# A change to a kernel

A Trainium2 kernel in Tile for eight cores. Each change is traced through the code before it is run; then its result is given, and at the end why.

## The inputs

From the reference program:

~~~python
kernel_name = 'mk_adaln_d1_jaxref_r4_e501ff'
_drawn_inputs = setup_float32
def setup_float32(seed: int=0):
    np.random.seed(seed)
    _w = jnp.asarray
    def _L0_attn_setup():
        import jax, jax.numpy as jnp
        import numpy as np
        N_HEAD = 16
        key = jax.random.key(0)
        k1, k2, k3 = jax.random.split(key, 3)
        B, T, C = (4, 512, 512)
        x = jax.random.normal(k1, (B, T, C), dtype=jnp.float32)
        W_attn = jax.random.normal(k2, (3 * C, C), dtype=jnp.float32) * 0.02
        W_proj = jax.random.normal(k3, (C, C), dtype=jnp.float32) * 0.02
        return {'x': x, 'W_attn': W_attn, 'W_proj': W_proj}
    _L0_attn_in = _L0_attn_setup()
    def _L0_ffn_setup():
        import jax, jax.numpy as jnp
        import numpy as np
        B, P = (32, 64)
        DIMS = [512, 1024, 1024, 512]
        key = jax.random.key(0)
        ks = jax.random.split(key, 7)
        def lin(k, fan_out, fan_in):
            s = 1.0 / np.sqrt(fan_in)
            return jax.random.uniform(k, (fan_out, fan_in), jnp.float32, -s, s)
        return {'classifier_input': jax.random.normal(ks[0], (B, P, DIMS[0]), jnp.float32), 'W1': lin(ks[1], DIMS[1], DIMS[0]), 'b1': jax.random.uniform(ks[2], (DIMS[1],), jnp.float32, -0.02, 0.02), 'W2': lin(ks[3], DIMS[2], DIMS[1]), 'b2': jax.random.uniform(ks[4], (DIMS[2],), jnp.float32, -0.02, 0.02), 'W3': lin(ks[5], DIMS[3], DIMS[2]), 'b3': jax.random.uniform(ks[6], (DIMS[3],), jnp.float32, -0.02, 0.02)}
    _L0_ffn_in = _L0_ffn_setup()
    _L0_c = _w((lambda *s: np.random.randn(*s).astype(np.float32) * 0.05)(8, 512))
    _L0_wmod = _w((lambda *s: np.random.randn(*s).astype(np.float32) * 0.05)(512, 6 * 512) * 512 ** (-0.5))
    _d = {'L0_attn_x': _L0_attn_in['x'], 'L0_attn_W_attn': _L0_attn_in['W_attn'], 'L0_attn_W_proj': _L0_attn_in['W_proj'], 'L0_ffn_W1': _L0_ffn_in['W1'], 'L0_ffn_b1': _L0_ffn_in['b1'], 'L0_ffn_W2': _L0_ffn_in['W2'], 'L0_ffn_b2': _L0_ffn_in['b2'], 'L0_ffn_W3': _L0_ffn_in['W3'], 'L0_ffn_b3': _L0_ffn_in['b3'], 'L0_c': _L0_c, 'L0_wmod': _L0_wmod}
    _x0 = _d['L0_attn_x']
    _d['L0_attn_x'] = jax.random.normal(jax.random.fold_in(jax.random.key(0), 1), (8, 512, 512), dtype=_x0.dtype)
    del _x0
    return _d
def setup_float32(seed=0):
    import zlib
    import numpy as np
    out = dict(_drawn_inputs(seed))
    spreads = {}
    factors = {'L0_attn_W_attn': 8.0,
     'L0_attn_W_proj': 8.0,
     'L0_ffn_W1': 10.56,
     'L0_ffn_b1': 64.0,
     'L0_ffn_b2': 64.0,
     'L0_ffn_b3': 63.723,
     'L0_ffn_W2': 2.973}
    for name, (base, spread) in spreads.items():
        noise = np.random.default_rng([zlib.crc32(name.encode()), seed]).standard_normal(out[name].shape)
        drawn = base * np.exp(spread * noise) if base else spread * noise
        out[name] = jnp.asarray(drawn.astype(out[name].dtype))
    for name, factor in factors.items():
        out[name] = (out[name] * factor).astype(out[name].dtype)
    return out
def setup_inputs():
    return {k: jnp.asarray(v).astype(jnp.bfloat16) for k, v in setup_float32(0).items()}
~~~

## The kernel

This version passes the check below. Lines that stand in the diff are not repeated here, as marked.

~~~python
import concourse.bass as bass
import concourse.tile as tile
from concourse import mybir
from concourse.libnrt import PhysicalAddress, TRN2_NUM_CORES_PER_NODE
from concourse.replica_groups import (
    get_dma_mask_from_physical,
    logical_to_physical_core_id,
)
F32 = mybir.dt.float32
BF16 = mybir.dt.bfloat16
ALU = mybir.AluOpType
ACT = mybir.ActivationFunctionType
AX = mybir.AxisListType
ENG = mybir.EngineType
P = 128
# ... lines 16 to 28 stand in the diff
def input_shard_spec():
    return {
        "L0_attn_x": (BATCH, None, None),
# ... lines 32 to 90 stand in the diff
    phys0 = logical_to_physical_core_id(mine - rank, node)
    me = logical_to_physical_core_id(mine, node)
    target = PhysicalAddress.from_phys(phys0, node_id=node)
    mask = get_dma_mask_from_physical(me, phys0)
    return rank, target.pnc, target.rid, mask
def kernel(tc, ins, outs):
    nc = tc.nc
    x = ins["L0_attn_x"][0]
    c = ins["L0_c"]
    wat, wpr = ins["L0_attn_W_attn"], ins["L0_attn_W_proj"]
    w1, w2, w3 = ins["L0_ffn_W1"], ins["L0_ffn_W2"], ins["L0_ffn_W3"]
    b1, b2, b3 = ins["L0_ffn_b1"], ins["L0_ffn_b2"], ins["L0_ffn_b3"]
    wmod = ins["L0_wmod"]
    out = outs[0]
    V, S, G, T = nc.vector, nc.scalar, nc.gpsimd, nc.tensor
    from contextlib import ExitStack
# ... lines 107 to 114 stand in the diff
        S.dma_start(out=c_sb[:], in_=c[0, :].rearrange("(k p) -> p k", p=P))
        for i in range(4):
            nc.sync.dma_start(out=x_sb[:, i, :], in_=x[i * P:(i + 1) * P, :])
        wm = cp.tile([P, 4, 3072], BF16, name="wm")
        wmr = wmod.rearrange("(k p) j -> p k j", p=P)
        for j in (0, 512):
            nc.sync.dma_start(out=wm[:, :, j:j + 512], in_=wmr[:, :, j:j + 512])
        waT = cp.tile([P, 4, 1536], BF16, name="waT")
        wpT = cp.tile([P, 4, 512], BF16, name="wpT")
        w1T = cp.tile([P, 4, 1024], BF16, name="w1T")
        w2T = cp.tile([P, 8, 1024], BF16, name="w2T")
        w3T = cp.tile([P, 8, 512], BF16, name="w3T")
        for f0, f1 in ((0, 256), (512, 768), (1024, 1536), (256, 512), (768, 1024)):
            nc.sync.dma_start_transpose(out=waT[:, :, f0:f1], in_=wat[f0:f1, :])
        b_sb = cp.tile([20, P], BF16, name="b_sb")
        nc.sync.dma_start(out=b_sb[0:8, :], in_=b1.rearrange("(k p) -> k p", p=P))
        nc.sync.dma_start(out=b_sb[8:16, :], in_=b2.rearrange("(k p) -> k p", p=P))
        nc.sync.dma_start(out=b_sb[16:20, :], in_=b3.rearrange("(k p) -> k p", p=P))
        nc.sync.dma_start(out=wm[:, :, 1024:3072], in_=wmr[:, :, 1024:3072])
        nc.sync.dma_start_transpose(out=wpT[:], in_=wpr[:, :])
        for f in range(2):
            nc.sync.dma_start_transpose(
                out=w1T[:, :, f * 512:(f + 1) * 512], in_=w1[f * 512:(f + 1) * 512, :])
        for f in range(4):
            nc.sync.dma_start_transpose(
                out=w2T[:, :, f * 256:(f + 1) * 256], in_=w2[f * 256:(f + 1) * 256, :])
        for f in range(2):
            nc.sync.dma_start_transpose(
                out=w3T[:, :, f * 256:(f + 1) * 256], in_=w3[f * 256:(f + 1) * 256, :])
        ident = cp.tile([P, P], BF16, name="ident")
        G.memset(ident[:], 0.0)
        G.affine_select(out=ident[:], in_=ident[:], compare_op=ALU.not_equal, fill=1.0,
# ... lines 147 to 153 stand in the diff
        V.memset(eps[:], 1e-5)
        one = cp.tile([P, 1], F32, name="one")
        V.memset(one[:], 1.0)
        mhalf = cp.tile([P, 4], F32, name="mhalf")
# ... lines 158 to 168 stand in the diff
        S.activation(ca[:], ca[:], ACT.Ln, bias=one[:])
        th = wk.tile([P, 4], F32, name="th")
        V.scalar_tensor_tensor(out=th[:], in0=c_sb[:], scalar=0.0, in1=ca[:], op0=ALU.min, op1=ALU.subtract)
        S.activation(th[:], th[:], ACT.Exp)
        V.tensor_tensor(out=th[:], in0=th[:], in1=c_sb[:], op=ALU.mult)
        sc = cp.tile([P, 3, 4], BF16, name="sc")
        for q in range(3):
            V.tensor_copy(out=sc[:, q, :], in_=th[:])
            if q < 2:
# ... lines 178 to 184 stand in the diff
                             rhs=sc[:, :, k], start=(k == 0), stop=(k == 3))
            V.tensor_reduce(out=md[:, j0:j1], in_=mp[:], axis=AX.X, op=ALU.add)
        def layernorm(src, dst, w):
            n = len(src)
            st = wk.tile([P, n, 6], F32, name="st" + w)
            mv = wk.tile([P, n, 2], F32, name="mv" + w)
            for k in range(n):
                V.bn_stats(out=st[:, k, :], in_=src[k])
                V.bn_aggr(out=mv[:, k, :], in_=st[:, k, :])
            rs = wk.tile([P, n], F32, name="rs" + w)
            S.activation(rs[:], mv[:, :, 1], ACT.Ln, bias=eps[:])
            S.activation(rs[:], rs[:], ACT.Exp, scale=-0.5)
            for k in range(n):
                V.tensor_scalar(out=dst[k], in0=src[k], scalar1=mv[:, k, 0:1], scalar2=rs[:, k:k + 1],
                                op0=ALU.subtract, op1=ALU.mult)
        xn = cp.tile([P, 4, 512], BF16, name="xn")
        for i in (0, 2):
            layernorm([x_sb[:, i, :], x_sb[:, i + 1, :]], [xn[:, i, :], xn[:, i + 1, :]], "1")
        mod_cols(0, 8)
# ... lines 204 to 210 stand in the diff
                S.activation(h1T[:, ct, :], tp[:], ACT.Identity, bias=md[:, ct:ct + 1], scale=md[:, 4 + ct:5 + ct])
            else:
                V.tensor_scalar(out=h1T[:, ct, :], in0=tp[:], scalar1=md[:, 4 + ct:5 + ct],
                                scalar2=md[:, ct:ct + 1], op0=ALU.mult, op1=ALU.add)
        cm = cp.tile([P, 2, 544], BF16, name="cm")
        lN, lT = (cm[:, k, 0:512].rearrange("p (b q) -> p b q", b=4) for k in (0, 1))
        rN, rT = cm[:, 0, 512:544], cm[:, 1, 512:544]
        h = slice(0, 32)
        G.memset(cm[h], 0.0)
        G.affine_select(out=lN[h], in_=lN[h], compare_op=ALU.not_equal, fill=1.0,
                        base=-1, pattern=[[32, 4], [-1, P]], channel_multiplier=1)
        G.affine_select(out=lN[0:1], in_=lN[0:1], compare_op=ALU.is_ge, fill=1.0,
                        base=0, pattern=[[-32, 4], [1, P]], channel_multiplier=0)
        G.affine_select(out=rN[h], in_=rN[h], compare_op=ALU.is_gt, fill=-1e30,
                        base=0, pattern=[[-1, 32]], channel_multiplier=1)
        G.affine_select(out=lT[h], in_=lT[h], compare_op=ALU.not_equal, fill=1.0,
                        base=0, pattern=[[32, 4], [-1, P]], channel_multiplier=1)
        G.memset(lT[0:1], 0.0)
        G.affine_select(out=lT[0:1], in_=lT[0:1], compare_op=ALU.is_gt, fill=1.0,
                        base=32, pattern=[[32, 4], [-1, P]], channel_multiplier=0)
        G.affine_select(out=rT[h], in_=rT[h], compare_op=ALU.is_ge, fill=-1e30,
                        base=0, pattern=[[1, 32]], channel_multiplier=-1)
        G.memset(rT[0:1], -1e30)
        for r in range(1, 4):
            G.tensor_copy(out=cm[32 * r:32 * r + 32], in_=cm[h])
        sel4 = cp.tile([P, 4], BF16, name="sel4")
        G.memset(sel4[:], 0.0)
        for r in range(4):
            G.affine_select(out=sel4[:], in_=sel4[:], compare_op=ALU.not_equal, fill=-1.0,
                            base=-32 * r, pattern=[[-1, 4]], channel_multiplier=1)
        sel = cp.tile([P, 4, P], BF16, name="sel")
        G.tensor_copy(out=sel[:], in_=sel4[:, :, None].to_broadcast([P, 4, P]))
# ... lines 243 to 250 stand in the diff
            def run(eng):
                if eng == "ACT":
                    S.activation(dst, src[0], ACT.Copy)
                else:
                    V.tensor_copy(out=dst, in_=src[0])
            return run
        def by_row(eng, dst, src, scale):
            if eng == "ACT":
                S.activation(dst, src, ACT.Copy, scale=scale)
            else:
                V.tensor_scalar(out=dst, in0=src, scalar1=scale, scalar2=None, op0=ALU.mult)
        EVAC = {"ACT": 0.5, "DVE": 0.62}
        def qk(g, prio):
            out = []
# ... lines 265 to 286 stand in the diff
        gate = cp.tile([P, 12], F32, name="gate")
        def folds(prio):
            reduced = []
# ... lines 290 to 310 stand in the diff
                sg = wk.tile([P, 2, 4], F32, name="sg")
                V.tensor_scalar(out=ab[:], in0=md2, scalar1=-1.0, scalar2=0.25, op0=ALU.mult, op1=ALU.max)
                V.tensor_scalar(out=sg[:], in0=md2, scalar1=0.0, scalar2=2.0, op0=ALU.is_ge, op1=ALU.mult)
                V.tensor_tensor(out=ab[:], in0=ab[:], in1=md2, op=ALU.max)
                V.tensor_scalar(out=md[:, 16:20], in0=md[:, 16:20], scalar1=1.0, scalar2=None, op0=ALU.add)
                V.scalar_tensor_tensor(out=gate[:, 0:8].rearrange("p (a b) -> p a b", b=4), in0=sg[:], scalar=-1.0,
                                       in1=ab[:], op0=ALU.add, op1=ALU.mult)
                V.tensor_tensor(out=gate[:, 8:12], in0=gate[:, 4:8], in1=bT[:, 16:20], op=ALU.mult)
            gt = add("gates", prio, {"DVE": 0.85}, gates, reduced + [bt])
            rows = []
            for q in range(3):
                dgs, gp = [], []
                def diag(eng, q=q, dgs=dgs):
                    for ct in range(4):
                        dg = wk.tile([P, P], BF16, name="dg", bufs=12)
# ... lines 326 to 359 stand in the diff
            sq, mp, mT, sk, PT = {}, [], [], [], []
# ... lines 361 to 367 stand in the diff
                            k0 = i * P + 32 * b
                            T.matmul(sq[r][:, :, k0:k0 + 32], lhsT=lN[pr, b, :], rhs=rN[pr, None, :].to_broadcast([32, ng, 32]),
                                     start=(b == 0), stop=False, skip_group_check=True)
                    for gi in range(ng):
                        for r in rs:
                            pr = slice(32 * r, 32 * r + 32)
                            T.matmul(sq[r][:, gi, :], lhsT=QT[pr, g0 + gi, i * P:n * P], rhs=KT[pr, g0 + gi, 0:n * P],
# ... lines 375 to 398 stand in the diff
                        T.matmul(sk[r][:, :, i, 32 * b:32 * b + 32], lhsT=lT[pr, b, :],
                                 rhs=rT[pr, None, :].to_broadcast([32, ng, 32]),
                                 start=(b == 0), stop=False, skip_group_check=True)
                for gi in range(ng):
                    for j in range(n):
                        for r in range(4):
                            pr = slice(32 * r, 32 * r + 32)
                            T.matmul(sk[r][:, gi, j, :], lhsT=KT[pr, g0 + gi, j * P:(j + 1) * P],
                                     rhs=QT[pr, g0 + gi, i * P:n * P], start=False, stop=False, skip_group_check=True)
                for gi in range(ng):
                    for r in range(4):
# ... lines 410 to 426 stand in the diff
                                for r in range(4):
                                    h = (g0 + s0 + gi) * 4 + r
                                    lhsT = ones[:, 0:32] if kind else vsb[:, j, h * 32:(h + 1) * 32]
# ... lines 430 to 448 stand in the diff
            mv = wk.tile([P, 2], F32, name="mv2", bufs=4)
            ve = wk.tile([P, 1], F32, name="ve2", bufs=4)
            rs = wk.tile([P, 1], F32, name="rs2", bufs=4)
            xn2 = wk.tile([P, 512], BF16, name="xn2", bufs=4)
            h2 = wk.tile([P, 4, P], BF16, name="h2", bufs=4)
# ... lines 454 to 460 stand in the diff
                V.bn_stats(out=st[:], in_=x1[:])
# ... lines 462 to 473 stand in the diff
            xbj = add(f"xb{i}", prio + 5, {"POOL": 1.15}, lambda eng: G.tensor_tensor(
# ... lines 475 to 482 stand in the diff
                    fp = []
                    ms = []
# ... lines 485 to 526 stand in the diff
                    first = arm.logical % TRN2_NUM_CORES_PER_NODE
# ... lines 528 to 552 stand in the diff
~~~

## The check

Each version is built for the chip and then run in the instruction-level simulator with its race detector on. The run must end, and the outputs must be finite and agree with the reference within bounds. A version can fail by a data race, a semaphore race, a deadlock, NaN or inf, wrong values, a read of memory that it has not written, or a refusal by the build. The simulator fills memory that was never written with NaN and refuses most reads of bytes that still belong to an earlier tile. Tile gives a tile its slot at its first write; tiles of one tag take their slots in the order in which the code first writes them, while other ready work may be reordered; a deadlock over slots is found when the kernel is built.

## Change 1, to the kernel above

~~~diff
--- before.py
+++ after.py
@@ -16,13 +16,38 @@
 BATCH = ("core_a", "core_b", "hbm")
 NG = {0: 4, 1: 2, 2: 1, 3: 1}
 SCALE = float(32.0 ** -0.5)
-SBANKS = 6
 ORDER = (2, 0, 1, 3)
 SPLIT = ((0, 1, 2, 3),)
 VPRIO = 105
 FOLD = 360
 LEAD = 90
-LOOK = (2,)
+SEQ = """
+qk5 qk1 qk0 qke0:ACT qke5:DVE qke1:DVE S31.0 mx31.2 mx31.3 mx31.1 mx31.0 qk4 qke4:ACT qk3 qke3:ACT S10.0
+mx10.2 mx10.1 open mx10.0 mx10.3 qk7 bt btc qk6 qke7:ACT S23.0 mx23.0 mx23.3 mx23.2 mx23.1 mtp31 mT31:ACT
+mtp10 mT10:ACT qk2 S20.0 mx20.3 mx20.2 mx20.1 mx20.0 v2 qke2:ACT qke6:ACT S00.0 mx00.3 mx00.2 ve2:ACT mx00.0
+mod1 modr1 mtp23 mT23:ACT mod0 ST10 v1 ex10.1 modr0 mx00.1 gates diag0:DVE S33.0 mx33.2 ex10.0 mtp00 ex10.3
+ex10.2 ve1:ACT mx33.3 mx33.1 mx33.0 mT00:ACT v3 ve3:ACT gp0 gpe0:ACT wp1 ST00 ex00.0 wp0 ex00.1 S12.0 mx12.0
+mx12.2 mx12.3 ex00.2 mtp33 mT33:ACT mx12.1 ex00.3 v0 ve0:ACT mtp20 mT20:ACT ST33 ex33.3 wp3 wp2 ex33.2 S21.0
+mx21.2 ex33.0 mx21.0 AV10.0 ln10.0 mx21.3 mx21.1 er10.0 mu10.0 ex33.1 ST20 diag1:DVE ex20.2 S22.0 mx22.3
+mx22.2 ex20.3 ex20.0 mtp12 AV00.0 ex20.1 mx22.0 ln00.0 mT12:ACT AV00.2 ln00.2 er00.0 er00.2 mx22.1 AV20.0
+ln20.0 er20.0 ST12 ex12.2 ex12.3 mtp22 mu00.0 mu00.2 mT22:DVE mu20.0 gp1 ex12.0 gpe1:DVE S30.0 mtp21 mT21:ACT
+mx30.1 mx30.0 ex12.1 ST22 ex22.2 w33 ex22.1 ex22.0 mx30.3 mx30.2 S32.0 mx32.3 ex22.3 mx32.1 AV12.0 ln12.0
+er12.0 ST31 ex31.1 ex31.3 ex31.2 mx32.2 ex31.0 pj0 mx32.0 ST23 ex23.3 ex23.1 mtp32 mT32:ACT ex23.0 mu12.0 pj1
+x10 w37 ST21 bs0 pw0 ex23.2 ex21.2 ex21.1 AV22.0 ex21.3 sbr AV23.0 ln23.0 diag2:DVE ln22.0 x11 bs1 er23.0
+mu23.0 ST32 AV31.0 ex21.0 AV21.0 ex32.1 xn0 mtp30 ex32.2 b1mm tp0 er22.0 pw1 xn1 mu22.0 ln21.0 er21.0 mu21.0
+mT30:ACT ex32.0 tp1 w10:DVE w34 b1 ex32.3 pj2 w13:DVE w11:DVE ST30 h20:ACT ex30.1 w12:DVE h21:DVE ex30.2 f10.0
+f10.1 f10.2 f10.4 f11.0 x12 bs2 pw2 r10.0:ACT xn2 f10.3 r10.2:DVE f10.5 AV33.0 AV32.0 ex30.3 ex30.0 AV30.0 tp2
+ln32.0 er32.0 w35 ln31.0 er31.0 gp2 h22:ACT f10.6 w31 r10.4:DVE mu32.0 f11.1 ln30.0 f10.7 r10.6:ACT er30.0
+f12.4 w36 f12.5 f12.6 f12.7 mu30.0 r12.6:DVE ln33.0 er33.0 gpe2:DVE xb0 f12.0 f12.1 f12.2 f20.0 f12.3
+r12.2:ACT f20.1 r20.0:DVE f11.4 f11.5 r11.0:ACT f20.4 r12.0:ACT f11.6 f11.7 mu31.0 w30 w32 mu33.0 pj3 f11.2
+f11.3 r11.4:DVE r12.4:ACT f22.4 f22.0 f22.1 r22.0:ACT f22.2 f22.3 x13 bs3 pw3 xb3 xn3 f22.5 r11.2:ACT
+r22.4:DVE f22.6 tp3 f22.7 f20.2 f20.3 f20.5 f20.6 r22.2:ACT r11.6:DVE f21.4 r22.6:DVE f32.0.0 f32.2.0 f32.4.0
+f32.6.0 xb2 res2.0 send2.0 h23:ACT f13.0 f13.1 f13.2 f13.3 r13.2:ACT r20.4:DVE f20.7 xb1 r20.6:ACT f21.5 f21.0
+f21.1 r20.2:DVE f30.0.0 f30.2.0 f30.4.0 f30.6.0 res0.0 f21.6 f21.7 r21.6:ACT f21.2 r21.0:ACT f21.3 r21.2:ACT
+f13.4 f13.5 f13.6 f13.7 r21.4:DVE f31.0.0 f31.2.0 r13.4:ACT f31.4.0 r13.6:DVE f31.6.0 res1.0 r13.0:ACT send0.0
+send1.0 f23.0 f23.1 f23.2 f23.3 r23.0:ACT f23.4 f23.5 f23.6 r23.4:ACT f23.7 r23.6:DVE r23.2:ACT f33.0.0
+f33.2.0 f33.4.0 f33.6.0 res3.0 f33.0.256 send3.0 f33.2.256 f33.4.256 f33.6.256 res3.256 send3.256
+""".split()
 RELU = -300
 LN = -200
 TAIL = (500, 500, 500, 500)
@@ -32,59 +57,42 @@
         "L0_c": (BATCH, None),
     }
 class Plan:
-    CROSS, SAME = 0.2, 0.1
-    def __init__(self, slots):
-        self.free = {k: [0.0] * n for k, n in slots.items()}
-        self.left, self.jobs, self.log = [], [], []
-    def add(self, name, prio, cost, run, deps=(), mode=None, take=(), give=(), after=0.0):
+    CROSS, SAME, SWITCH = 0.2, 0.1, 0.11
+    def __init__(self, pools):
+        self.pools = pools
+        self.free = {b: 0.0 for b in range(len(pools))}
+        self.jobs = {}
+        self.banks = []
+    def add(self, name, prio, cost, run, deps=(), mode=None, take=0, give=(), after=0.0):
+        assert name not in self.jobs, name
         job = dict(name=name, prio=prio, cost=cost, run=run, deps=[d for d in deps if d], mode=mode,
-                   take=list(take), give=list(give), after=after, end=None, eng=None)
-        self.left.append(job)
+                   take=take, give=list(give), after=after, end=None, eng=None, banks=[])
+        self.jobs[name] = job
         return job
-    def start(self, job, eng, busy, mode):
-        t = max(busy[eng], job["after"])
-        for d in job["deps"]:
-            if d["end"] is None:
-                return None
-            lag = 0.0 if eng == d["eng"] == "PE" else self.SAME if eng == d["eng"] else self.CROSS
-            t = max(t, d["end"] + lag)
-        for pool in set(job["take"]):
-            n = job["take"].count(pool)
-            have = sorted(self.free[pool])
-            if len(have) < n:
-                return None
-            t = max(t, have[n - 1] + self.CROSS)
-        if eng == "PE" and job["mode"] != mode:
-            t = max(t, busy[eng] + 0.11)
-        return t
-    def trace(self):
+    def bank(self, shape, dtype, name):
+        return self.pools[self.banks.pop(0)].tile(shape, dtype, name=name, tag="b")
+    def trace(self, seq):
         busy, mode = {"PE": 0.0, "ACT": 0.0, "DVE": 0.0, "POOL": 0.0}, None
-        while self.left:
-            ready = []
-            for job in self.left:
-                best = None
-                for eng, cost in job["cost"].items():
-                    t = self.start(job, eng, busy, mode)
-                    if t is not None and (best is None or t + cost < best[0] + job["cost"][best[1]]):
-                        best = (t, eng)
-                if best:
-                    ready.append((best[0], best[1], job))
-            t0, eng, _ = min(ready, key=lambda r: (r[0], r[2]["prio"]))
-            t, eng, job = min((r for r in ready if r[1] == eng and r[0] <= t0 + 0.15),
-                              key=lambda r: (r[2]["prio"], r[0]))
-            self.left.remove(job)
-            for pool in job["take"]:
-                self.free[pool].sort()
-                self.free[pool].pop(0)
+        assert len(seq) == len(self.jobs)
+        for item in seq:
+            name, _, eng = item.partition(":")
+            job = self.jobs[name]
+            eng = eng or next(iter(job["cost"]))
+            t = max(busy[eng] + (self.SWITCH if eng == "PE" and job["mode"] != mode else 0.0), job["after"])
+            for d in job["deps"]:
+                t = max(t, d["end"] + (0.0 if eng == d["eng"] == "PE" else self.SAME if eng == d["eng"] else self.CROSS))
+            for _ in range(job["take"]):
+                b = min(self.free, key=lambda b: (self.free[b], b))
+                t = max(t, self.free.pop(b) + self.CROSS)
+                job["banks"].append(b)
             if eng == "PE":
                 mode = job["mode"]
             job["eng"], job["end"] = eng, t + job["cost"][eng]
             busy[eng] = job["end"]
-            for pool in job["give"]:
-                self.free[pool].append(job["end"])
-            self.log.append((t, job["end"], eng, job["name"]))
+            for d, k in job["give"]:
+                self.free[d["banks"][k]] = job["end"]
+            self.banks = list(job["banks"])
             job["run"](eng)
-        return max(busy.values())
 def rank0_route(arm):
     node, rank = arm.pa.node_id, arm.logical % 8
     mine = arm.logical % TRN2_NUM_CORES_PER_NODE
@@ -107,8 +115,7 @@
     with ExitStack() as ctx:
         cp = ctx.enter_context(tc.sbuf_pool(name="const", bufs=1))
         wk = ctx.enter_context(tc.sbuf_pool(name="work", bufs=2))
-        ps = ctx.enter_context(tc.psum_pool(name="ps", bufs=SBANKS))
-        pg = ctx.enter_context(tc.psum_pool(name="pg", bufs=8 - SBANKS))
+        banks = [ctx.enter_context(tc.psum_pool(name=f"bank{b}", bufs=1)) for b in range(8)]
         S.preload_act_table_set("natural_log_exp_and_others")
         x_sb = cp.tile([P, 4, 512], BF16, name="x_sb")
         c_sb = cp.tile([P, 4], BF16, name="c_sb")
@@ -147,7 +154,7 @@
                         base=0, pattern=[[-1, P]], channel_multiplier=1)
         zero = cp.tile([P, 512], BF16, name="zero")
         V.memset(zero[:], 0.0)
-        warm = ps.tile([P, 512], F32, name="warm", tag="s")
+        warm = banks[7].tile([P, 512], F32, name="warm", tag="b")
         for k in range(20):
             T.matmul(warm[:], lhsT=zero[:, 0:P], rhs=zero[:], start=True, stop=True)
         eps = cp.tile([P, 1], F32, name="eps")
@@ -158,11 +165,11 @@
         G.memset(mhalf[:], -0.5)
         ones = cp.tile([P, P], BF16, name="ones")
         V.memset(ones[:], 1.0)
-        M = []
+        M = {}
         for i in range(4):
-            m = cp.tile([P, P], BF16, name=f"M{i}")
-            V.memset(m[:], 0.0)
-            M.append(m)
+            for g0 in range(0, 4, NG[i]):
+                M[i, g0] = cp.tile([P, P], BF16, name=f"M{i}{g0}")
+                G.memset(M[i, g0][:], 0.0)
         ca = wk.tile([P, 4], F32, name="ca")
         S.activation(ca[:], c_sb[:], ACT.Abs)
         S.activation(ca[:], ca[:], ACT.Exp, scale=-1.0)
@@ -178,7 +185,7 @@
                 V.tensor_tensor(out=th[:], in0=th[:], in1=sc[:, q, :], op=ALU.subtract)
         md = cp.tile([P, 24], F32, name="md")
         def mod_cols(j0, j1):
-            mp = pg.tile([P, j1 - j0, 3], F32, name="mp", tag="g")
+            mp = banks[4].tile([P, j1 - j0, 3], F32, name="mp", tag="b")
             for j in range(j0, j1):
                 for k in range(4):
                     T.matmul(mp[:, j - j0, :], lhsT=wm[:, k, j * P:(j + 1) * P],
@@ -204,7 +211,7 @@
         V.tensor_scalar(out=md[:, 4:8], in0=md[:, 4:8], scalar1=1.0, scalar2=None, op0=ALU.add)
         h1T = cp.tile([P, 4, 512], BF16, name="h1T")
         for ct in range(4):
-            tp = ps.tile([P, 512], BF16, name="tp", tag="s")
+            tp = banks[ct].tile([P, 512], BF16, name="tp", tag="b")
             for i in range(4):
                 T.transpose(tp[:, i * P:(i + 1) * P], xn[:, i, ct * P:(ct + 1) * P], ident[:])
             if ct % 2:
@@ -243,8 +250,8 @@
         QT = cp.tile([P, 4, 512], BF16, name="QT")
         KT = cp.tile([P, 4, 512], BF16, name="KT")
         vsb = cp.tile([P, 4, 512], BF16, name="vsb")
-        plan = Plan({"s": SBANKS, "g": 8 - SBANKS})
-        add = plan.add
+        plan = Plan(banks)
+        add, bank = plan.add, plan.bank
         def cols(n):
             return n / 1950.0
         def copy(dst, src):
@@ -265,22 +272,22 @@
             for ft, dst, after in ((g, QT, 2.7 * (g > 1)), (4 + g, KT, 3.9 * (g > 1))):
                 qp = []
                 def mm(eng, ft=ft, qp=qp):
-                    qp.append(pg.tile([P, 512], F32, name="qp", tag="g")[:])
+                    qp.append(bank([P, 512], F32, name="qp")[:])
                     for ct in range(4):
                         T.matmul(qp[0], lhsT=waT[:, ct, ft * P:(ft + 1) * P], rhs=h1T[:, ct, :],
                                  start=(ct == 0), stop=(ct == 3))
-                m = add(f"qk{ft}", prio, {"PE": cols(2048)}, mm, take="g", after=after)
-                out.append(add(f"qke{ft}", prio, EVAC, copy(dst[:, g, :], qp), [m], give="g"))
+                m = add(f"qk{ft}", prio, {"PE": cols(2048)}, mm, take=1, after=after)
+                out.append(add(f"qke{ft}", prio, EVAC, copy(dst[:, g, :], qp), [m], give=[(m, 0)]))
             return out
         def vproj(i, prio):
             vp = []
             def mm(eng):
-                vp.append(pg.tile([P, 512], F32, name="vp", tag="g")[:])
+                vp.append(bank([P, 512], F32, name="vp")[:])
                 for ct in range(4):
                     T.matmul(vp[0], lhsT=h1T[:, ct, i * P:(i + 1) * P], rhs=waT[:, ct, 1024:1536],
                              start=(ct == 0), stop=(ct == 3))
-            m = add(f"v{i}", prio, {"PE": cols(2048)}, mm, take="g", after=1.5)
-            return add(f"ve{i}", prio, EVAC, copy(vsb[:, i, :], vp), [m], give="g")
+            m = add(f"v{i}", prio, {"PE": cols(2048)}, mm, take=1, after=1.5)
+            return add(f"ve{i}", prio, EVAC, copy(vsb[:, i, :], vp), [m], give=[(m, 0)])
         gb_sb = cp.tile([P, 3, 512], BF16, name="gb_sb")
         bT = cp.tile([P, 20], F32, name="bT")
         b1T = cp.tile([P, 8], F32, name="b1T")
@@ -290,21 +297,21 @@
             for half in (0, 1):
                 j0, mp = 8 + 8 * half, []
                 def mm(eng, j0=j0, mp=mp):
-                    mp.append(pg.tile([P, 8, 3], F32, name="mp", tag="g"))
+                    mp.append(bank([P, 8, 3], F32, name="mp"))
                     for j in range(8):
                         for k in range(4):
                             T.matmul(mp[0][:, j, :], lhsT=wm[:, k, (j0 + j) * P:(j0 + j + 1) * P],
                                      rhs=sc[:, :, k], start=(k == 0), stop=(k == 3))
                 def red(eng, j0=j0, mp=mp):
                     V.tensor_reduce(out=md[:, j0:j0 + 8], in_=mp[0][:], axis=AX.X, op=ALU.add)
-                m = add(f"mod{half}", prio, {"PE": 0.9}, mm, take="g", after=11.4)
-                reduced.append(add(f"modr{half}", prio, {"DVE": 0.1}, red, [m], give="g"))
+                m = add(f"mod{half}", prio, {"PE": 0.9}, mm, take=1, after=11.4)
+                reduced.append(add(f"modr{half}", prio, {"DVE": 0.1}, red, [m], give=[(m, 0)]))
             bp = []
             def biasT(eng):
-                bp.append(pg.tile([P, 20], BF16, name="bp", tag="g"))
+                bp.append(bank([P, 20], BF16, name="bp"))
                 T.transpose(bp[0][:], b_sb[:], ident[0:20, 0:20])
-            bt = add("bt", prio, {"PE": 0.05}, biasT, take="g", after=5.5)
-            bt = add("btc", prio, {"DVE": 0.1}, lambda eng: V.tensor_copy(out=bT[:], in_=bp[0][:]), [bt], give="g")
+            bt = add("bt", prio, {"PE": 0.05}, biasT, take=1, after=5.5)
+            bt = add("btc", prio, {"DVE": 0.1}, lambda eng: V.tensor_copy(out=bT[:], in_=bp[0][:]), [bt], give=[(bt, 0)])
             def gates(eng):
                 md2 = md[:, 8:24].rearrange("p (a b) -> p a b", b=4)[:, 0:4:3, :]
                 ab = wk.tile([P, 2, 4], F32, name="ab")
@@ -326,34 +333,33 @@
                         by_row(eng, dg[:], ident[:], gate[:, q * 4 + ct:q * 4 + ct + 1])
                         dgs.append(dg)
                 def spread(eng, dgs=dgs, gp=gp):
-                    gp.append(pg.tile([P, 512], F32, name="gp", tag="g")[:])
+                    gp.append(bank([P, 512], F32, name="gp")[:])
                     for ct in range(4):
                         T.matmul(gp[0][:, ct * P:(ct + 1) * P], lhsT=ones[:], rhs=dgs[ct][:], start=True, stop=True)
                 d = add(f"diag{q}", prio + q, {"DVE": 0.65, "ACT": 1.2}, diag, [gt])
-                m = add(f"gp{q}", prio + q, {"PE": cols(512)}, spread, [d], take="g")
-                rows.append(add(f"gpe{q}", prio + q, EVAC, copy(gb_sb[:, q, :], gp), [m], give="g"))
+                m = add(f"gp{q}", prio + q, {"PE": cols(512)}, spread, [d], take=1)
+                rows.append(add(f"gpe{q}", prio + q, EVAC, copy(gb_sb[:, q, :], gp), [m], give=[(m, 0)]))
             wps = [add(f"wp{c}", prio + 1, {"DVE": 0.35}, lambda eng, c=c: V.tensor_tensor(
                 out=wpT[:, c, :], in0=wpT[:, c, :], in1=gb_sb[:, 0, :], op=ALU.mult), [rows[0]], after=13.5)
                 for c in range(4)]
             b1p, sbr = [], wk.tile([P, 4], BF16, name="sbr")
             def b1mm(eng):
-                b1p.append(pg.tile([P, 8], F32, name="b1p", tag="g"))
+                b1p.append(bank([P, 8], F32, name="b1p"))
                 for ft in range(8):
                     for ct in range(4):
                         T.matmul(b1p[0][:, ft:ft + 1], lhsT=w1T[:, ct, ft * P:(ft + 1) * P], rhs=sbr[:, ct:ct + 1],
                                  start=(ct == 0), stop=(ct == 3))
             sb = add("sbr", prio + 1, {"DVE": 0.08}, lambda eng: V.tensor_copy(out=sbr[:], in_=md[:, 12:16]), reduced)
-            m = add("b1mm", prio + 2, {"PE": 0.9}, b1mm, [sb], take="g", after=17.5)
+            m = add("b1mm", prio + 2, {"PE": 0.9}, b1mm, [sb], take=1, after=17.5)
             b1 = add("b1", prio + 2, {"DVE": 0.1}, lambda eng: V.tensor_tensor(
-                out=b1T[:], in0=b1p[0][:], in1=bT[:, 0:8], op=ALU.add), [m, bt], give="g")
+                out=b1T[:], in0=b1p[0][:], in1=bT[:, 0:8], op=ALU.add), [m, bt], give=[(m, 0)])
             w1s = [add(f"w1{c}", prio + 3, {"DVE": 0.41, "ACT": 1.1}, lambda eng, c=c: by_row(
                 eng, w1T[:, c, :], w1T[:, c, :], md[:, 16 + c:17 + c]), [gt, m]) for c in range(4)]
             w3s = [add(f"w3{c}", prio + 3, {"POOL": 1.1}, lambda eng, c=c: G.tensor_tensor(
                 out=w3T[:, c, :], in0=w3T[:, c, :], in1=gb_sb[:, 1, :], op=ALU.mult), [rows[1]], after=31.0) for c in range(8)]
             return wps, rows, w1s + [b1], w3s
         aT = [cp.tile([P, 4, P], BF16, name=f"aT{i}") for i in range(4)]
-        st_jobs = []
-        def attention(i, g0, prio, qkdeps, vdeps):
+        def attention(i, g0, prio, qkdeps, vdeps, pt, ptdeps):
             ng, n = NG[i], i + 1
             w = ng * n * P
             name = f"{i}{g0}"
@@ -361,7 +367,7 @@
             def scores(rs):
                 def run(eng):
                     for r in rs:
-                        sq[r] = ps.tile([P, ng, n * P], F32, name="sq", tag="s")
+                        sq[r] = bank([P, ng, n * P], F32, name="sq")
                     for b in range(4):
                         for r in rs:
                             pr = slice(32 * r, 32 * r + 32)
@@ -375,24 +381,23 @@
                                      start=False, stop=(gi == ng - 1), skip_group_check=True)
                 return run
             mx = []
-            for rs, look in zip(SPLIT, LOOK):
-                before = st_jobs[-look] if len(st_jobs) >= look else None
-                m = add(f"S{name}.{rs[0]}", prio - LEAD, {"PE": cols(ng * P) + cols(w) + 0.05}, scores(rs), qkdeps + [before],
-                        mode=32, take="s" * len(rs))
+            for rs in SPLIT:
+                m = add(f"S{name}.{rs[0]}", prio - LEAD, {"PE": cols(ng * P) + cols(w) + 0.03}, scores(rs), qkdeps,
+                        mode=32, take=len(rs))
                 for r in rs:
                     mx.append(add(f"mx{name}.{r}", prio - LEAD, {"DVE": w / 960.0 + 0.065}, lambda eng, r=r: V.tensor_reduce(
-                        out=M[i][:, 32 * r + g0:32 * r + g0 + ng], in_=sq[r][:], axis=AX.X, op=ALU.max), [m], give="s"))
+                        out=M[i, g0][:, 32 * r + g0:32 * r + g0 + ng], in_=sq[r][:], axis=AX.X, op=ALU.max), [m], give=[(m, rs.index(r))]))
             def maxT(eng):
-                mp.append(ps.tile([P, P], BF16, name="mtp", tag="s"))
-                T.transpose(mp[0][:], M[i][:], ident[:])
+                mp.append(bank([P, P], BF16, name="mtp"))
+                T.transpose(mp[0][:], M[i, g0][:], ident[:])
             def maxcopy(eng):
-                mT.append(wk.tile([P, P], BF16, name="mT", bufs=3))
+                mT.append(wk.tile([P, P], BF16, name="mT", bufs=11))
                 copy(mT[0][:], [mp[0][:]])(eng)
-            m = add(f"mtp{name}", prio, {"PE": 0.07}, maxT, mx, take="s")
-            mt = add(f"mT{name}", prio - 1, {"DVE": 0.14, "ACT": 0.21}, maxcopy, [m], give="s")
+            m = add(f"mtp{name}", prio, {"PE": 0.07}, maxT, mx, take=1)
+            mt = add(f"mT{name}", prio - 1, {"DVE": 0.14, "ACT": 0.21}, maxcopy, [m], give=[(m, 0)])
             def probs(eng):
                 for r in range(4):
-                    sk.append(ps.tile([P, ng, n, P], F32, name="sk", tag="s"))
+                    sk.append(bank([P, ng, n, P], F32, name="sk"))
                 for b in range(4):
                     for r in range(4):
                         pr = slice(32 * r, 32 * r + 32)
@@ -410,17 +415,16 @@
                         pr = slice(32 * r, 32 * r + 32)
                         T.matmul(sk[r][:, gi, :, :], lhsT=sel[pr, g0 + gi, :], rhs=mT[0][pr, None, :].to_broadcast([32, n, P]),
                                  start=False, stop=(gi == ng - 1), skip_group_check=True)
-                PT.append(wk.tile([P, 4, ng, n, P], BF16, name="PT", bufs=3))
-            m = add(f"ST{name}", prio, {"PE": cols(ng * P) + 2 * cols(w) + 0.05}, probs, [mt], mode=32, take="ssss")
-            st_jobs.append(m)
+                PT.append(pt[:, 0:4 * w].rearrange("p (r g j q) -> p r g j q", r=4, g=ng, j=n))
+            m = add(f"ST{name}", prio, {"PE": cols(ng * P) + 2 * cols(w) + 0.03}, probs, [mt] + ptdeps, mode=32, take=4)
             ex = [add(f"ex{name}.{r}", prio, {"ACT": w / 1200.0 + 0.06}, lambda eng, r=r: S.activation(
-                PT[0][:, r], sk[r][:], ACT.Exp, scale=SCALE), [m], give="s") for r in range(4)]
+                PT[0][:, r], sk[r][:], ACT.Exp, scale=SCALE), [m], give=[(m, r)]) for r in range(4)]
             nsub = min(ng, 2)
             done = []
             for s0 in range(0, ng, nsub):
                 av, rec = [], []
                 def outs(eng, s0=s0, av=av):
-                    av.append(pg.tile([P, 2, nsub, P], F32, name="av", tag="g"))
+                    av.append(bank([P, 2, nsub, P], F32, name="av"))
                     for kind in (1, 0):
                         for gi in range(nsub):
                             for j in range(n):
@@ -430,19 +434,19 @@
                                     T.matmul(av[0][32 * r:32 * r + 32, kind, gi, :], lhsT=lhsT,
                                              rhs=PT[0][:, r, s0 + gi, j, :], start=(j == 0), stop=(j == n - 1))
                 def logden(eng, av=av, rec=rec):
-                    rec.append(wk.tile([P, nsub, P], F32, name="rec", bufs=3))
+                    rec.append(cp.tile([P, nsub, P], F32, name=f"rec{name}{s0}"))
                     S.activation(rec[0][:], av[0][:, 1], ACT.Ln)
-                m = add(f"AV{name}.{s0}", prio, {"PE": 2 * nsub * n * (cols(P) + 0.004) + 0.05}, outs, ex + vdeps, mode="col", take="g")
-                ln = add(f"ln{name}", prio - 1, {"ACT": 0.06 + nsub * 0.107}, logden, [m])
-                er = add(f"er{name}", prio - 1, {"ACT": 0.1 + nsub * 0.107}, lambda eng, rec=rec: S.activation(
+                m = add(f"AV{name}.{s0}", prio, {"PE": 2 * nsub * n * (cols(P) + 0.004) + 0.05}, outs, ex + vdeps, mode="col", take=1)
+                ln = add(f"ln{name}.{s0}", prio - 1, {"ACT": 0.06 + nsub * 0.107}, logden, [m])
+                er = add(f"er{name}.{s0}", prio - 1, {"ACT": 0.1 + nsub * 0.107}, lambda eng, rec=rec: S.activation(
                     rec[0][:], rec[0][:], ACT.Exp, scale=-1.0), [ln])
-                done.append(add(f"mu{name}", prio, {"DVE": 0.07 + nsub * 0.134}, lambda eng, s0=s0, av=av, rec=rec: V.tensor_tensor(
-                    out=aT[i][:, g0 + s0:g0 + s0 + nsub, :], in0=av[0][:, 0], in1=rec[0][:], op=ALU.mult), [er], give="g"))
+                done.append(add(f"mu{name}.{s0}", prio, {"DVE": 0.07 + nsub * 0.134}, lambda eng, s0=s0, av=av, rec=rec: V.tensor_tensor(
+                    out=aT[i][:, g0 + s0:g0 + s0 + nsub, :], in0=av[0][:, 0], in1=rec[0][:], op=ALU.mult), [er], give=[(m, 0)]))
             return done
         res = cp.tile([P, 4, 512], BF16, name="res")
         land = cp.tile([P, 7, 4, 512], BF16, name="land")
         def ffn(i, lnp, prio, heads, wps, rows, w1s, w3s):
-            yp, tp2, op = [], [], []
+            yp, tp2 = [], []
             x1 = cp.tile([P, 512], BF16, name=f"x1{i}")
             xb = cp.tile([P, 512], F32, name=f"x1b{i}")
             st = wk.tile([P, 6], F32, name="st2", bufs=4)
@@ -454,7 +458,7 @@
             g1 = wk.tile([P, 8, P], BF16, name="g1", bufs=4)
             g2 = wk.tile([P, 8, P], BF16, name="g2", bufs=4)
             def proj(eng):
-                yp.append(pg.tile([P, 512], F32, name="yp", tag="g")[:])
+                yp.append(bank([P, 512], F32, name="yp")[:])
                 for ct in range(4):
                     T.matmul(yp[0], lhsT=aT[i][:, ct, :], rhs=wpT[:, ct, :], start=(ct == 0), stop=(ct == 3))
             def stats(eng):
@@ -462,12 +466,12 @@
                 V.bn_aggr(out=mv[:], in_=st[:])
                 V.tensor_scalar(out=ve[:], in0=mv[:, 1:2], scalar1=1e-5, scalar2=None, op0=ALU.add)
             def flip(eng):
-                tp2.append(pg.tile([P, 4, P], BF16, name="tp2", tag="g")[:])
+                tp2.append(bank([P, 4, P], BF16, name="tp2")[:])
                 for ct in range(4):
                     T.transpose(tp2[0][:, ct, :], xn2[:, ct * P:(ct + 1) * P], ident[:])
-            m = add(f"pj{i}", lnp, {"PE": cols(2048)}, proj, heads + wps, take="g")
+            m = add(f"pj{i}", lnp, {"PE": cols(2048)}, proj, heads + wps, take=1)
             m = add(f"x1{i}", lnp, {"DVE": 0.62}, lambda eng: V.tensor_tensor(
-                out=x1[:], in0=yp[0], in1=x_sb[:, i, :], op=ALU.add), [m], give="g")
+                out=x1[:], in0=yp[0], in1=x_sb[:, i, :], op=ALU.add), [m], give=[(m, 0)])
             bs = add(f"bs{i}", lnp, {"DVE": 1.0}, stats, [m])
             pw = add(f"pw{i}", lnp, {"POOL": 0.6}, lambda eng: G.tensor_tensor(
                 out=rs[:], in0=ve[:], in1=mhalf[:, 0:1], op=ALU.pow), [bs])
@@ -475,8 +479,8 @@
                 out=xb[:], in0=x1[:], in1=gb_sb[:, 2, :], op=ALU.add), [m, rows[2], pw])
             m = add(f"xn{i}", lnp, {"DVE": 0.34}, lambda eng: V.tensor_scalar(
                 out=xn2[:], in0=x1[:], scalar1=mv[:, 0:1], scalar2=rs[:], op0=ALU.subtract, op1=ALU.mult), [pw])
-            m = add(f"tp{i}", lnp, {"PE": cols(512)}, flip, [m], take="g")
-            ins_ = [add(f"h2{i}", lnp, EVAC, copy(h2[:], tp2), [m], give="g")] + w1s
+            m = add(f"tp{i}", lnp, {"PE": cols(512)}, flip, [m], take=1)
+            ins_ = [add(f"h2{i}", lnp, EVAC, copy(h2[:], tp2), [m], give=[(m, 0)])] + w1s
             for l, (w, nk, src, dst, bt, b0, after) in enumerate(((w1T, 4, h2, g1, b1T, 0, 0.0), (w2T, 8, g1, g2, bT, 8, 25.6))):
                 outs_ = []
                 for f0 in (0, 4):
@@ -485,42 +489,48 @@
                     for f in range(4):
                         def mm(eng, f=f, f0=f0, fp=fp, w=w, nk=nk, src=src):
                             if not fp:
-                                fp.append(pg.tile([P, 4, P], F32, name="fp", tag="g"))
+                                fp.append(bank([P, 4, P], F32, name="fp"))
                             for ct in range(nk):
                                 T.matmul(fp[0][:, f, :], lhsT=w[:, ct, (f0 + f) * P:(f0 + f + 1) * P], rhs=src[:, ct, :],
                                          start=(ct == 0), stop=(ct == nk - 1))
                         ms.append(add(f"f{l + 1}{i}.{f0 + f}", prio + 1 + l + f0 / 10 - f / 100, {"PE": nk * cols(P)}, mm, ins_ + ms[-1:],
-                                      take="" if ms else "g", after=after))
-                    def relus(eng, f0=f0, fp=fp, dst=dst, bt=bt, b0=b0):
-                        for f in range(4):
-                            d, sr = dst[:, f0 + f, :], fp[0][:, f, :]
-                            bias = bt[:, b0 + f0 + f:b0 + f0 + f + 1]
-                            if eng == "DVE":
-                                V.tensor_scalar(out=d, in0=sr, scalar1=bias, scalar2=0.0, op0=ALU.add, op1=ALU.max)
-                            else:
-                                S.activation(d, sr, ACT.Relu, bias=bias)
-                    outs_.append(add(f"r{l + 1}{i}.{f0}", prio + RELU + 1 + l + f0 / 10, {"DVE": 0.82, "ACT": 1.02}, relus, ms, give="g"))
+                                      take=not ms, after=after))
+                    for f in (0, 2):
+                        def relus(eng, f=f, f0=f0, fp=fp, dst=dst, bt=bt, b0=b0):
+                            for q in (f, f + 1):
+                                d, sr = dst[:, f0 + q, :], fp[0][:, q, :]
+                                bias = bt[:, b0 + f0 + q:b0 + f0 + q + 1]
+                                if eng == "DVE":
+                                    V.tensor_scalar(out=d, in0=sr, scalar1=bias, scalar2=0.0, op0=ALU.add, op1=ALU.max)
+                                else:
+                                    S.activation(d, sr, ACT.Relu, bias=bias)
+                        outs_.append(add(f"r{l + 1}{i}.{f0 + f}", prio + RELU + 1 + l + f0 / 10, {"DVE": 0.41, "ACT": 0.51}, relus,
+                                         [ms[f + 1]], give=[(ms[0], 0)]))
                 ins_ = outs_
-            ms = []
-            for c in range(0, 8, 2):
-                def mm(eng, c=c):
-                    if not c:
-                        op.append(pg.tile([P, 512], F32, name="op", tag="g")[:])
-                    for ct in (c, c + 1):
-                        T.matmul(op[0], lhsT=g2[:, ct, :], rhs=w3T[:, ct, :], start=(ct == 0), stop=(ct == 7))
-                ms.append(add(f"f3{i}.{c}", prio + 3, {"PE": cols(1024)}, mm, ins_ + w3s + ms[-1:], take="" if ms else "g"))
-            return add(f"res{i}", prio + 3, {"DVE": 0.62}, lambda eng: V.tensor_tensor(
-                out=res[:, i, :], in0=op[0], in1=xb[:], op=ALU.add), [ms[-1], xbj], give="g")
+            done = []
+            parts = ((0, 256), (256, 512)) if i == ORDER[-1] else ((0, 512),)
+            for o0, o1 in parts:
+                op, ms = [], []
+                for c in range(0, 8, 2):
+                    def mm(eng, c=c, op=op, o0=o0, o1=o1):
+                        if not c:
+                            op.append(bank([P, o1 - o0], F32, name="op")[:])
+                        for ct in (c, c + 1):
+                            T.matmul(op[0], lhsT=g2[:, ct, :], rhs=w3T[:, ct, o0:o1], start=(ct == 0), stop=(ct == 7))
+                    ms.append(add(f"f3{i}.{c}.{o0}", prio + 3, {"PE": cols(2 * (o1 - o0))}, mm, ins_ + w3s + ms[-1:], take=not ms))
+                done.append((o0, o1, add(f"res{i}.{o0}", prio + 3, {"DVE": 0.07 + (o1 - o0) / 930.0}, lambda eng, op=op, o0=o0, o1=o1: V.tensor_tensor(
+                    out=res[:, i, o0:o1], in0=op[0], in1=xb[:, o0:o1], op=ALU.add), [ms[-1], xbj], give=[(ms[0], 0)])))
+            return done
         group = {}
         def open_gather(eng):
             group["cc"] = ctx.enter_context(tc.collective(
-                replica_groups=[list(range(8))], shared_outs=[land[:]], sems=4))
-        def send(i):
+                replica_groups=[list(range(8))], shared_outs=[land[:]], sems=5))
+        def send(i, o0, o1, sem):
             cc = group["cc"]
             for arm in tc.SwitchCoreId([ENG.Pool, ENG.SP]):
                 rank, pnc, rid, mask = rank0_route(arm)
                 if rank:
-                    cc.remote_dma(land[:, rank - 1, i, :], res[:, i, :], remote_sem=cc.sems[i],
+                    cc.remote_dma(land[:, rank - 1, i, o0:o1], res[:, i, o0:o1], remote_sem=cc.sems[sem],
                                   pid=pnc, routing_id=rid, dma_engine_mask=mask)
                 else:
                     cc.wait_entry_barrier(synchronizes=[land[:]])
@@ -528,25 +538,35 @@
                     me = logical_to_physical_core_id(first, arm.pa.node_id)
                     total = sum(get_dma_mask_from_physical(
                         logical_to_physical_core_id(first + r, arm.pa.node_id), me).bit_count() for r in range(1, 8))
-                    nc.sync.dma_start(out=out[0, i * P:(i + 1) * P, :], in_=res[:, i, :])
-                    cc.wait_inc(cc.sems[i], total, acquire=[land[:, :, i, :]])
-                    nc.sync.dma_start(
-                        out=out[1:8, i * P:(i + 1) * P, :].rearrange("b p o -> p b o"), in_=land[:, :, i, :])
-        last = [add("open", 0, {"POOL": 1.0}, open_gather, after=31.0)]
+                    nc.sync.dma_start(out=out[0, i * P:(i + 1) * P, o0:o1], in_=res[:, i, o0:o1])
+                    cc.wait_inc(cc.sems[sem], total, acquire=[land[:, :, i, o0:o1]])
+                    nc.sync.dma_start(out=out[1:8, i * P:(i + 1) * P, o0:o1].rearrange("b p o -> p b o"),
+                                      in_=land[:, :, i, o0:o1])
+        last = add("open", 0, {"POOL": 1.0}, open_gather, after=31.0)
+        sent = 0
         qks, vs = {}, []
         for g in range(4):
             qks[g] = qk(g, 100 * g - 30)
             if g == 0:
                 vs = [vproj(i, VPRIO) for i in range(4)]
         wps, rows, w1s, w3s = folds(FOLD)
+        job = plan.jobs
+        wmf = wm[:].rearrange("p k j -> p (k j)")
+        pts = [(cp.tile([P, 2048], BF16, name=f"PT{k}")[:], []) for k in range(3)]
+        pts.append((xn[:].rearrange("p k j -> p (k j)"), []))
+        pts += [(wmf[:, k * 2048:(k + 1) * 2048], [job["mod0"], job["mod1"]]) for k in range(6)]
+        pts.append((h1T[:].rearrange("p k j -> p (k j)"), [job[f"qk{f}"] for f in range(8)] + [job[f"v{k}"] for k in range(4)]))
         prio = 100
         for k, i in enumerate(ORDER):
             heads = []
             for g0 in range(0, 4, NG[i]):
                 deps = [d for g in range(g0, g0 + NG[i]) for d in qks[g]]
-                heads += attention(i, g0, prio, deps, vs)
+                heads += attention(i, g0, prio, deps, vs, *pts.pop(0))
                 prio += 100
             done = ffn(i, prio + LN, prio + TAIL[k], heads, wps, rows, w1s, w3s)
-            last.append(add(f"send{i}", prio, {"POOL": 1.0}, lambda eng, i=i: send(i), [done, last[-1]]))
+            for o0, o1, job in done:
+                last = add(f"send{i}.{o0}", prio, {"POOL": 1.0},
+                           lambda eng, a=(i, o0, o1, sent): send(*a), [job, last])
+                sent += 1
         with tc.manual_schedule(engines={ENG.PE, ENG.Activation, ENG.DVE, ENG.Pool}):
-            plan.trace()
+            plan.trace(SEQ)
~~~

### Trace

1. Hunks in order.
- Constants: `SBANKS` and `LOOK` go, and `SEQ`, a fixed order of job names, comes in.
- `Plan`: eight banks replace pools "s" and "g". `take` is a count, `give` names (job, k), and `trace(seq)` picks banks by the least free time.
- Pools: `ps` and `pg` become eight PSUM pools with `bufs=1` and one tag "b".
- `warm` goes to bank 7, `mp` to bank 4 and `tp` to banks 0 to 3.
- `M` becomes one tile per (i, g0), and its memset moves from Vector to GpSimd.
- All jobs move to `bank(...)` with `give=[(m, k)]`.
- Attention: `PT` becomes a view of a passed buffer, `mT` has 11 buffers, and `rec` is a const tile per sub-group.
- `ffn`: the relu job is split in two, and the last block's output into two column halves.
- Gather: `sems=5`, and the sends are sliced by columns.
- End: the `pts` list reuses `xn`, `wm` and `h1T`, and `plan.trace(SEQ)` closes.

2. Space. Const tiles: x_sb 4096, wm 24576, waT 12288, wpT 4096, w1T 8192, w2T 16384, w3T 8192, xn and h1T 8192, cm 2176, sel 1024, QT/KT/vsb 12288, gb_sb 3072, aT 4096, res 4096, land 28672, x1 4096, xb 8192, three PT 12288, rec 8192 (eight of 512 and four of 1024), M 2816, and small tiles about 2270. That is about 179300. Work: dg 3072, mT 2816, xn2 and h2 8192, g1 and g2 16384, and small ones about 1090, or about 31550. The total of about 210850 stays under the about 208 KiB that the Trainium skill's SBUF page gives as usable. It closes with about 2 KiB over.

3. PT views. There are 4 + 1 + 2 + 4 = 11 units, and `pts` holds 3 + 1 + 6 + 1 = 11. The need is `4 * w`: 1536 for i=2 and 2048 otherwise, and each view has 2048. Units 00, 10, 12, 30, 31 and 32 get `wm`; `mod1` and `mod0` stand before `ST10` in `SEQ`. Unit 33 gets `h1T`; its last reader `v0` stands before `ST33`. Unit 23 gets `xn`, last read by the transposes of the prologue. These reuses are ordered.

4. `M` memset on GpSimd is in SBUF, which is legal. It writes all 128 columns before `mx` writes its own and the transpose `mtp` reads them.

5. Sends: `sent` runs 0 to 4 against `sems=5`. `res3.0` and `res3.256` precede their sends. Nothing is out of range.

6. Scores and probabilities: `give=[(m, rs.index(r))]` and `give=[(m, r)]` match the order in which `self.banks.pop(0)` hands banks out. Each bank is given once, by its only reader.

7. Relus. Does each bank come back only when its tile is finished? Both halves, f=0 and f=2, carry `give=[(ms[0], 0)]`, and `self.free[d["banks"][k]] = job["end"]` runs at the first of them. The bank then counts as free while the other half is unread, or even while matmuls f+2 and f+3 are unwritten. The harm depends on whether someone takes it in between.

8. First trip: `f10.0 f10.1 f10.2 f10.4 f11.0 x12 bs2 pw2 r10.0:ACT xn2 f10.3 r10.2:DVE`. No job that takes a bank lies between `r10.0` and `r10.2`. The same holds for `r10.4` to `r10.6`. These are harmless.

9. State before `f12.4`: held are AV31, AV33, AV30, the f11.0 tile (bank C) and gp2. Free are three: the tp2 bank (from h22), the f10.4 bank and the AV32 bank. `f12.4` takes one (call its bank D). `mu30.0` gives a bank, `r12.6:DVE` gives D with `r12.4` outstanding, and `gpe2:DVE` gives a bank. `f12.0` (bank E) and `f20.0` (bank F) take the two old ones left.

10. Then `r12.2` gives E early, and `r20.0:DVE` gives F early, after only `f20.0` and `f20.1`. `f11.4` takes the mu30 bank, `r11.0` gives C early, and `f20.4` takes D, whose time precedes gpe2's since both are on DVE. Is that already fatal? D's pending reader `r12.4` needs only `f12.5`, which is earlier on PE, so `f20.4` would merely stall until `r12.4` ends. That alone is no cycle.

11. Next takers: with times counted from the end of `f12.7`, D is about 0.7, gpe2 1.3, F 2.7, C 2.8; then `mu31.0` 2.9, `mu33.0` 3.1, E (given again by `r12.0`) 3.3, the f11.4 bank 3.5, and D again by `r12.4` at 3.8, though `f20.4` holds it. `pj3` takes the gpe2 bank. `f22.4` then takes the least, F.

12. Who still uses F's old tile? `SEQ` reads `f22.4 f22.0 f22.1 ... f22.6 tp3 f22.7 f20.2 f20.3 f20.5`. The f20.0 tile is still to be written by `f20.2` and `f20.3`, and read by `r20.2`, all after `f22.4`. The pool has `bufs=1`, so the new tile gets its slot only when the old one is released, and the release follows all its accessors. `f22.4` waits for `f20.3`, and `f20.3` stands behind `f22.4` on PE, whose order the manual schedule fixes. That is a cycle.

13. Does this hang on the estimated times? mu30, D and gpe2 precede F on DVE, while `mu31`, `mu33` and `r11.4` follow it there. Only the ACT gives (C, E, D again) could come ahead of F. Before `f20.2` three more takers run: `f22.4`, `f22.0` and `tp3`. Avoiding F would mean taking all three ACT entries, but D then belongs to `f20.4`, whose tile still awaits `f20.5` to `f20.7`, later on PE than all three takers. That choice closes a cycle too.

14. Remaining: `range(job["take"])` with `not ms` is 0 or 1, which is fine. The names built by `add` do not collide on inspection. The token count of `SEQ` against 398 jobs was not counted out, though every group looked at is complete.

15. Weighing: the double give hands F to `f22.4` before `f20.2` and `f20.3` have filled it. With one slot per bank and a fixed PE order the wait can never be met. The forecast is a deadlock over slots, found when the kernel is built, ahead of any numeric effect.

Verdict before the run: it deadlocks (chance of passing: 6 in 100).

### Result

The version deadlocked.

~~~text
concourse.bass_interp.DeadlockException: Deadlock detected!
Tile rec002_1155 (needed by I-1156, InstActivation from kernel.py::438) is waiting for a slot of tag 'rec002' (without tag= or offset=, a tile's tag is its name) of pool 'const' (bufs=1); all of that tag's slots are held by rec002_1134.
Tile gp_1241 (needed by I-1242, InstMatmult from kernel.py::338) is waiting for a slot of tag 'b' of pool 'bank6' (bufs=1); all of that tag's slots are held by av_1115.
If the tiles on a line above must be live at the same time, raise bufs= for their tag or give some of them another tag.
Core 0, ins I-1157, InstActivation from kernel.py::441 deadlocked waiting for instruction I-1156, InstActivation from kernel.py::438 to start in instruction I-1157
Core 0, ins I-1158, InstActivation from kernel.py::441 deadlocked waiting for instruction I-1156, InstActivation from kernel.py::438 to complete in instruction I-1158
Core 0, ins I-1158, InstActivation from kernel.py::441 deadlocked waiting for instruction I-1157, InstActivation from kernel.py::441 to start in instruction I-1158
Core 0, ins I-1186, InstActivation from kernel.py::438 deadlocked waiting for instruction I-1158, InstActivation from kernel.py::441 to start in instruction I-1186
Core 0, ins I-1232, InstActivation from kernel.py::420 deadlocked waiting for instruction I-1187, InstActivation from kernel.py::441 to start in instruction I-1232
Core 0, ins I-1233, InstActivation from kernel.py::420 deadlocked waiting for instruction I-1232, InstActivation from kernel.py::420 to start in instruction I-1233
Core 0, ins I-1236, InstTensorTensor from kernel.py::443 deadlocked waiting for instruction I-1157, InstActivation from kernel.py::441 to complete in instruction I-1236
Core 0, ins I-1237, InstTensorTensor from kernel.py::443 deadlocked waiting for instruction I-1156, InstActivation from kernel.py::438 to complete in instruction I-1237
Core 0, ins I-1237, InstTensorTensor from kernel.py::443 d
~~~

## Trying a fix

`rec002_1155`, needed by I-1156 at line 438, waits for the `const` slot that `rec002_1134` holds. `logden` binds `av` and `rec` but not `s0`, so the name `f"rec{name}{s0}"` is read after the loop. Unit 00 has `s0` 0 and 2, and both tiles become `rec002`. `SEQ` puts `ln00.2` before `er00.0` on ACT, and the first tile is released only after `er00.0` and `mu00.0`: a cycle. `gp_1241`, waiting on `av_1115` in `bank6`, likely follows from it. The message is cut. The repair binds `s0` at definition. Separately, step 7's double give is real: the relu halves run in either order, so dropping one give is no cure. A bank must return after its last giver, which one rule in `Plan` supplies.

~~~diff
--- before.py
+++ after.py
@@ -67,5 +67,7 @@
         assert name not in self.jobs, name
         job = dict(name=name, prio=prio, cost=cost, run=run, deps=[d for d in deps if d], mode=mode,
-                   take=take, give=list(give), after=after, end=None, eng=None, banks=[])
+                   take=take, give=list(give), after=after, end=None, eng=None, banks=[], uses={})
+        for d, k in job["give"]:
+            d["uses"].setdefault(k, []).append(job)
         self.jobs[name] = job
         return job
@@ -91,5 +93,7 @@
             busy[eng] = job["end"]
             for d, k in job["give"]:
-                self.free[d["banks"][k]] = job["end"]
+                ends = [u["end"] for u in d["uses"][k]]
+                if None not in ends:
+                    self.free[d["banks"][k]] = max(ends)
             self.banks = list(job["banks"])
             job["run"](eng)
@@ -434,5 +438,5 @@
                                     T.matmul(av[0][32 * r:32 * r + 32, kind, gi, :], lhsT=lhsT,
                                              rhs=PT[0][:, r, s0 + gi, j, :], start=(j == 0), stop=(j == n - 1))
-                def logden(eng, av=av, rec=rec):
+                def logden(eng, s0=s0, av=av, rec=rec):
                     rec.append(cp.tile([P, nsub, P], F32, name=f"rec{name}{s0}"))
                     S.activation(rec[0][:], av[0][:, 1], ACT.Ln)
~~~

Unit 00 gets `rec000` and `rec002`, the space already counted in step 2, so `ln00.2` no longer waits for `mu00.0`. Each bank is now retaken only after all its givers stand earlier in `SEQ`. The new risk is an empty `free`: recounted, the held banks reach eight at `S33.0`, `tp0`, `ST30`, `gp2` and `f20.4`, but never nine. Left are a race or wrong value in the reused buffers or the five sends that the deadlock hid. Chance of passing: 85 in 100.

The patched version passed the check.

The run confirms that the patched version builds and passes; it was not run on a chip. Binding `s0` cures the fault and keeps the order of `SEQ`, the const `rec` tiles and the split relus. The `uses` rule adds no dependency between jobs; it changes the estimated times and which bank a later job is handed, and so which earlier use of a bank that job waits for. No run tested either hunk alone, so whether the double give would hang by itself is not proven.

## Why change 1 failed

The deciding rules are Python's late binding, which the code shows, and, from the message, one slot per tag in a pool with `bufs=1` where the tile has no `bufs=` of its own, together with the order on ACT that the manual schedule fixes. A variable that a deferred function does not bind is read when `trace` runs the job. The kernel before change 1 took `rec` from `wk` with `bufs=3` and no `s0` in the name, and its relus were one job with one give.

A deadlock over slots is found when the kernel is built, so nothing reaches a chip.

The trace in hindsight. The forecast was right, but by a wrong cause: steps 7 to 13 and 15 rest on the double give, which the message does not name.

Step 1: "`rec` is a const tile per sub-group" is false, since both sub-groups of unit 00 share one tag. No later step tested `logden`.

Step 2: "rec 8192 (eight of 512 and four of 1024)" is false for the failing version: three tags of 1024 make 7168. It holds for the patched version. The const list, as written, adds to about 179300.

Step 15: "ahead of any numeric effect" stands, but the reported cycle is over the `rec` tag.

Steps 9 to 13 rest on estimated times. The early `give` is visible in the code, and whether it alone hangs was not run. The patched version lacks it, through `uses`. The 398 jobs recount correctly.

To carry over. When a change makes a function defined in a loop run after that loop has moved on, check that each loop variable it reads is bound at its definition, for example as a default. Where the variable stands in a tile name, tiles meant to be separate otherwise share one tag, and with `bufs=1` a fixed engine order can close a cycle.
